# A change to a kernel

A Trainium2 kernel in raw Bass. Each change is traced through the code before it is run; then its result is given, and at the end why.

## The inputs

From the reference program:

~~~python
kernel_name = 'mk_flamingo_gated_d1_seqx_r4_356c52'
~~~

The reference program's inputs, by name, type and shape:

~~~text
x: float32 [32, 128, 512]
ctx_2048: float32 [32, 128, 512]
g_xattn: float32 [1]
g_ffn: float32 [1]
L0_xattn_q_w: float32 [512, 512]
L0_xattn_q_b: float32 [512]
L0_xattn_k_w: float32 [512, 512]
L0_xattn_k_b: float32 [512]
L0_xattn_v_w: float32 [512, 512]
L0_xattn_v_b: float32 [512]
L0_xattn_k_img_w: float32 [512, 512]
L0_xattn_k_img_b: float32 [512]
L0_xattn_v_img_w: float32 [512, 512]
L0_xattn_v_img_b: float32 [512]
L0_xattn_o_w: float32 [512, 512]
L0_xattn_o_b: float32 [512]
L0_xattn_norm_q_w: float32 [512]
L0_xattn_norm_k_w: float32 [512]
L0_xattn_norm_k_img_w: float32 [512]
L0_ffn_W_fc: float32 [2048, 512]
L0_ffn_W_proj: float32 [512, 2048]
~~~

## The kernel

This version passes the check below. Parts that the changes do not touch are left out, as marked.

~~~python
from contextlib import ExitStack
import concourse.bass as bass
from concourse import mybir
F32 = mybir.dt.float32
F16 = mybir.dt.float16
BF16 = mybir.dt.bfloat16
ALU = mybir.AluOpType
ACT = mybir.ActivationFunctionType
AX = mybir.AxisListType
P = 128
LN_EPS = 1e-5
QK_EPS = 1e-6
FFN_EPS = 2.0 ** -23
TINY = 1e-30
GROUP = 64
TERNARY_CLIP = 1.001171767711639404296875e-08
X_SCALE = 2.0 ** 10
W_MAX = 2.0 ** 10
W_SUM = 2.0 ** 15
C_MAX = 2.0 ** 14
QK_SCALE = 2.0 ** 10
V_SCALE = 2.0 ** -18
LOG_P_SCALE = 9.70406052783923
R_MAX = 181.0
def gated_cross_attention_kernel(nc, x, ctx_t, gains, wq_t, wk_t, wv_t, wo_t, q_b, k_b, o_b, norm_q, norm_k, v_b,
                                 w_fc_t, w_proj_t, out):
    NT = x.shape[0]
    D = x.shape[2]
    C = D // P
    HID = w_fc_t.shape[2]
    M = HID // P
    HD = 32
    H = D // HD
    J = 4
    NG = NT // J
    R = 2 * P
    UP = 4
    LAG = 4
    NU = HID * D // (P * 512)
    HALVES = 11
    TD = 3
    TABS = 4
    TAHEAD = 3
    PR = 3
    assert C == 4 and M == 4 * UP and H == 16 and NT % J == 0
    stack = ExitStack()
    with stack:
        def sb(name, shape, dt=F32):
            return stack.enter_context(nc.sbuf_tensor(name, shape, dt))
        def sem(name):
            return stack.enter_context(nc.semaphore(name))
        def sems(name, n):
            return [sem(f"{name}{i}") for i in range(n)]
        score_pair = stack.enter_context(nc.psum_tensor("score_pair", [P, 1024], F32))
        score_ps = [score_pair[:, 0:512], score_pair[:, 512:1024]]
        score_ps += [stack.enter_context(nc.psum_tensor(f"score_ps{i}", [P, 512], F32)) for i in (2, 3)]
        k_ps, q_ps, v_ps = score_ps[0:3]
        up_pair = stack.enter_context(nc.psum_tensor("up_pair", [P, 1024], F32))
        up_ps, up_b = up_pair[:, 0:512], up_pair[:, 512:1024]
        mix_pair = stack.enter_context(nc.psum_tensor("mix_pair", [P, 1024], F32))
        mix_ps, tr_a = mix_pair[:, 0:512], mix_pair[:, 512:1024]
        o_ps = tr_a
        fc_ps = mix_ps[:, 512 - 8 * NU:512]
        pv_ps = [bank[:, 0:8 * (HD + 1)].rearrange("p (b u d) -> p b u d", b=2, d=HD + 1) for bank in (mix_ps, tr_a)]
        wide_ps = [pair[:, :].rearrange("p (b k) -> p b k", b=2)[:, :, 0:8 * (HD + 1)].rearrange("p b (u c) -> p b u c", u=4)
                   for pair in (mix_pair, score_pair)]
# ... lines 67 to 72 left out
        minus_half = sb("minus_half", [P, 2])
        group_mean = sb("group_mean", [P, P], BF16)
        gain_in = sb("gain_in", [P, 2])
        gain = sb("gain", [P, 2])
# ... lines 77 to 138 left out
        kt_hi, kt_lo = kt[:, 0, :], kt[:, 1, :]
        warm_rows = w_hi[0][:, 0, 0:384]
        v_both = sb("v_both", [P, H, 2 * (HD + 1)], F16)
        v_hi, v_lo = v_both[:, :, 0:HD + 1], v_both[:, :, HD + 1:2 * (HD + 1)]
# ... lines 143 to 180 left out
        gain_in_ready, qb_in_ready, kb_in_ready, nq_in_ready, nk_in_ready, ob_in_ready, vb_in_ready = (
            sem(n) for n in ("gain_in_ready", "qb_in_ready", "kb_in_ready", "nq_in_ready", "nk_in_ready", "ob_in_ready",
                             "vb_in_ready"))
        stage_in = sems("stage_in", 6)
        w_top_spread, w_top_ready, w_scale_ready, w_hi_ready = (
            sem(n) for n in ("w_top_spread", "w_top_ready", "w_scale_ready", "w_hi_ready"))
        w_top_part = sems("w_top_part", 4)
        w_lo_ready = sems("w_lo_ready", 4)
# ... lines 189 to 200 left out
        dve_step = sem("dve_step")
        xt_first_ready, v_scale_ready = sem("xt_first_ready"), sem("v_scale_ready")
        ln1_ready, ln1_rstd_ready, xn_ready, xt_done, xhi_ready, xlo_ready, xt_in = (
            sem(n) for n in ("ln1_ready", "ln1_rstd_ready", "xn_ready", "xt_done", "xhi_ready", "xlo_ready", "xt_in"))
# ... lines 205 to 235 left out
        def need(eng, s, n):
            if n > 0:
                eng.wait_ge(s, n)
        def piece(t, f):
            return UP * t - 2 * UP + f
        def pairs_before(g, j):
            return 2 * g + j // 2 - 1
        def last_slot(t):
            return t == NT - 1
        def ternary_place(p):
            if p < NU // 2:
                return w1[:, p // 2, p % 2 * 1024:(p % 2 + 1) * 1024]
            return w2[:, 2 * p - NU:2 * p - NU + 2, :].rearrange("p m d -> p (m d)")
        def ternary_stage(b):
            if b < 2:
                return 4 + b, 1
            return (b - 2, 2) if b < 6 else (b - 4, 3)
        @block.sync
        def _(sp):
            def load_x(t, b):
                need(sp, x1_ready, t - 3)
                sp.dma_start(x_sb[b][:, :], x[bass.ds(t, 1), :, :]).then_inc(x_in[b], 16)
            def load_context(t, par):
                if t == 2:
                    sp.wait_ge(ctx_part_ready, 1)
                    sp.wait_ge(k_done, 1)
                    sp.wait_ge(v_done, 1)
                need(sp, clo_ready, t - 2)
                sp.dma_start(ctx_sb[par][:, :], ctx_t[bass.ds(t, 1), :, :]).then_inc(ctx_in[par], 16)
            def load_weight(s, w):
                sp.dma_start(stage[s], w).then_inc(stage_in[s], 16)
            def load_small(dst, src, done):
                sp.dma_start(dst[:, :], src).then_inc(done, 16)
# ... lines 269 to 278 left out
            def chunks(tile):
                return tile[:, :, :].rearrange("p s (c n) -> p (s c) n", c=C)
            def flat(rows):
                return rows[:, :, :].rearrange("p s d -> p (s d)")
            def transpose_x(t):
                sp.wait_ge(xlo_ready, t)
                sp.wait_ge(q_done, t)
                sp.dma_start_transpose(chunks(xt), flat(x_rows)).then_inc(xt_in, 16)
            def transpose_q(t):
                sp.wait_ge(qlo_ready, t + 1)
                need(sp, s_done, t)
                sp.dma_start_transpose(chunks(qt), flat(q_rows)).then_inc(qt_in, 16)
            def transpose_k(t):
                sp.wait_ge(klo_ready, t + 1)
                need(sp, s_done, t)
                sp.dma_start_transpose(chunks(kt), flat(k_rows)).then_inc(kt_in, 16)
            def transpose_x1(t):
                sp.wait_ge(flo_ready, t + 1)
                if t == 0:
                    sp.wait_ge(abs_ready, 2)
                    sp.wait_ge(sign_ready, 2)
                need(sp, up_done, 2 * UP * (t // 2 - 1))
                sp.dma_start_transpose(ft[t // 2 % 2][:, :, t % 2 * P:(t % 2 + 1) * P], flat(x1_rows)).then_inc(ft_in, 16)
            def transpose_p(t, b):
                n = 4 * t + b
                sp.wait_ge(plo_ready, n + 1)
                if b == 0:
                    need(sp, alo_ready, t)
                else:
                    need(sp, pv_done, n - 3)
                sp.dma_start_transpose(chunks(pt[b]), flat(p_rows[n % PR])).then_inc(pt_in[b], 16)
            def transpose_at(t):
                sp.wait_ge(alo_ready, t + 1)
                need(sp, o_done, t)
                sp.dma_start_transpose(chunks(at), flat(at_rows)).then_inc(at_in, 16)
            def store(t, i):
                sp.wait_ge(out_ready, t + 1)
                sp.dma_start(out[bass.ds(t, 1), :, :], out_sb[i % 2][:, :]).then_inc(out_free[i % 2], 16)
            def store_half(i):
                cols = slice(i * (D // 2), (i + 1) * (D // 2))
                sp.wait_ge(out_ready, NT + i)
                sp.dma_start(out[NT - 1, :, cols], out_sb[1][:, cols]).then_inc(out_free[1], 16)
            def last_transposes():
                t = NT - 1
                for b in range(4):
                    transpose_p(t, b)
                transpose_x1(t - 1)
                store(NT - LAG - 2, (NT - 2) % LAG)
                transpose_at(t)
                store(NT - LAG - 1, (NT - 1) % LAG)
                transpose_x1(t)
# ... lines 330 to 452 left out
            for i in range(2):
                sp.wait_ge(out_free[i], 16 * (NT // 2 + 1 + i))
        @block.tensor
        def _(pe):
            def first_rows():
                pe.wait_ge(consts_ready, 5)
                pe.wait_ge(xn_ready, 1)
                for c in range(C):
                    last = nc.tensor.transpose(tr_a[:, c * P:(c + 1) * P], xn[:, c * P:(c + 1) * P], ident[:, :])
                last.then_inc(xt_done, 1)
            def project(dst, hi, lo, w, done):
                for c in range(C):
                    col = slice(c * P, (c + 1) * P)
                    nc.tensor.matmul(dst[:, :], hi[:, col], w_hi[w][:, c, :], start=(c == 0), stop=False)
                    nc.tensor.matmul(dst[:, :], hi[:, col], w_lo[w][:, c, :], start=False, stop=False)
                    last = nc.tensor.matmul(dst[:, :], lo[:, col], w_hi[w][:, c, :], start=False, stop=(c == C - 1))
                last.then_inc(done, 1)
            def project_first(dst, rows, w, done):
                pe.wait_ge(stage_in[w], 16)
                for c in range(C):
                    last = nc.tensor.matmul(dst[:, :], rows[:, c * P:(c + 1) * P], stage[w][:, c * D:(c + 1) * D],
                                            start=(c == 0), stop=(c == C - 1))
                last.then_inc(done, 1)
            def first_query():
                pe.wait_ge(xt_first_ready, 1)
                project_first(q_ps, xt_first, 0, q_done)
            def first_key():
                pe.wait_ge(ctx_in[0], 16)
                project_first(k_ps, ctx_sb[0], 1, k_done)
            def first_value():
                pe.wait_ge(ctx_in[0], 16)
                project_first(v_ps, ctx_sb[0], 2, v_done)
            def spread(dst, column, done, eye=ident):
                nc.tensor.matmul(dst[:, 0:P], column.to_broadcast([P, P]), eye[:, :], start=True, stop=True).then_inc(done, 1)
            def ffn_up(g, j, f, dst, banks=2):
                t, i, n = J * g + j, (j // 2 + 1) % 2, UP * (j % 2) + f
                if n == 0:
                    pe.wait_ge(ft_in, 16 * t)
                need(pe, relu_ready, piece(t, f) - banks + 1)
                if piece(t, f) == 0:
                    pe.wait_ge(tern_ready, NU // 2)
                    pe.wait_ge(raw_ready, HALVES)
                if t == J and f == 0:
                    pe.wait_ge(tscale_ready, 2 * NU)
                if f == 1 and j % 2 == 0 and g < NG:
                    need(pe, hms_ready, pairs_before(g, j))
                for u in range(2):
                    m = 2 * n + u
                    half = slice(u * R, (u + 1) * R)
                    for c in range(C):
                        w = w1[:, c, m * P:(m + 1) * P]
                        nc.tensor.matmul(dst[:, half], w, ft[i][:, c, :], start=(c == 0), stop=False)
                        last = nc.tensor.matmul(dst[:, half], w, ft[i][:, C + c, :], start=False, stop=(c == C - 1))
                last.then_inc(up_done, 1)
            def ffn_down(t, blocks, dst, cols=slice(0, 512)):
                i = t // 2 % 2
                if 0 in blocks and dst is mix_ps:
                    pe.wait_ge(attn_ready, min(2 * NT, 2 * (t + LAG) + 2))
                for m in blocks:
                    if (t % 2 == 0 or t > NT - LAG) and m % 2 == 0:
                        pe.wait_ge(hlo_ready, UP * (t - t % 2) + m // 2 + 1)
                    if t == 0:
                        pe.wait_ge(tern_ready, (NU + m) // 2 + 1)
                    row = slice(m * R + t % 2 * P, m * R + t % 2 * P + P)
                    nc.tensor.matmul(dst[:, cols], ht_hi[i][:, row], w2[:, m, cols], start=(m == 0), stop=False)
                    last = nc.tensor.matmul(dst[:, cols], ht_lo[i][:, row], w2[:, m, cols], start=False, stop=(m == M - 1))
                    if m == M - 1:
                        last.then_inc(down_done, 1)
            def down_after(ready, n, t, blocks, dst, cols=slice(0, 512)):
                pe.wait_ge(ready, n)
                ffn_down(t, blocks, dst, cols)
            def square_sums(t):
                pe.wait_ge(hsum_ready, 2 * UP * (t // 2 + 1))
                pe.wait_ge(relu_ready, UP * (t + 2))
                for i in range(2):
                    nc.tensor.matmul(up_ps[:, i:i + 1], hh_sum[:, i * P:(i + 1) * P], ones_col[:, :], start=True,
                                     stop=True).then_inc(hss_done, 1)
            def square_sums_split(t):
                if t == 2:
                    pe.wait_ge(ones_b_ready, 1)
                pe.wait_ge(hpart_ready[3], t // 2)
                pe.wait_ge(relu_ready, UP * (t + 2))
                for i in range(2):
                    for n in range(3):
                        last = nc.tensor.matmul(up_ps[:, i:i + 1], hh_parts[:, n, i * P:(i + 1) * P], ones_b[:, 0:1],
                                                start=(n == 0), stop=(n == 2))
                    last.then_inc(hss_done, 1)
            def group_sum(n, dst):
                nc.tensor.matmul(dst, group_mean[:, :], abs_w[n // 2 % TABS][:, n % 2 * 512:(n % 2 + 1) * 512], start=True,
                                 stop=True).then_inc(gsum_done, 1)
            def ternary_pair(p, t=0):
                if p == 0:
                    pe.wait_ge(ctx_top_ready, 2)
                pe.wait_ge(abs_ready, p + 1)
                need(pe, raw_ready, p)
                group_sum(2 * p, up_ps)
                group_sum(2 * p + 1, up_b)
                if p < NU // 2:
                    need(pe, attn_ready, 2 * t - 1)
                    for k in range(8):
                        last = nc.tensor.matmul(fc_ps[:, 16 * p + 2 * k:16 * p + 2 * k + 2], abs_w[p % TABS][:, k * P:(k + 1) * P],
                                                group_mean[:, 0:P:GROUP], start=True, stop=True)
                    last.then_inc(fc_cols, 1)
            def ternary_half(n):
                pe.wait_ge(abs_ready, n // 2 + 1)
                pe.wait_ge(tscale_ready, n)
                group_sum(n, up_b)
            def scores(t):
                pe.wait_ge(qt_in, 16 * t + 16)
                pe.wait_ge(kt_in, 16 * t + 16)
                pe.wait_ge(qraw_ready, t + 1)
                pe.wait_ge(kraw_ready, t + 1)
                pe.wait_ge(vlo_ready, t + 1)
                need(pe, plo_ready, 4 * t)
                need(pe, attn_ready, 2 * t)
                for u in range(4):
                    col = slice(u * P, (u + 1) * P)
                    for n, (q, k) in enumerate(((qt_hi, kt_hi), (qt_hi, kt_lo), (qt_lo, kt_hi))):
                        for b in range(4):
                            row = slice(b * HD, (b + 1) * HD)
                            last = nc.tensor.matmul(score_ps[b][:, col], q[row, col], k[row, col], start=(n == 0),
                                                    stop=(n == 2))
                last.then_inc(s_done, 1)
            def values(t):
                need(pe, x1_ready, t)
                need(pe, out_ready, t - LAG)
                if t == 0:
                    pe.wait_ge(attn_set, 2)
                    pe.wait_ge(setup_dve, 1)
                if t == 2:
                    pe.wait_ge(fc_top_ready, 1)
                for b in range(4):
                    pe.wait_ge(pt_in[b], 16 * t + 16)
                    for u in range(4):
                        h = 4 * u + b
                        q = slice(u * P, (u + 1) * P)
                        dst = pv_ps[b // 2][:, b % 2, u, :]
                        nc.tensor.matmul(dst, pt[b][:, 0, q], v_hi[:, h, :], start=True, stop=False)
                        nc.tensor.matmul(dst, pt[b][:, 0, q], v_lo[:, h, :], start=False, stop=False)
                        last = nc.tensor.matmul(dst, pt[b][:, 1, q], v_hi[:, h, :], start=False, stop=True)
                    last.then_inc(pv_done, 1)
            def wide_values(t, banks):
                if 0 in banks:
                    need(pe, x1_ready, t)
                    need(pe, out_ready, t - LAG)
                for b in banks:
                    pe.wait_ge(pt_in[b], 16 * t + 16)
                    if b == 2:
                        pe.wait_ge(kraw_ready, t + 2)
                    if b == 3:
                        pe.wait_ge(qraw_ready, t + 2)
                    for u in range(4):
                        h = 4 * u + b
                        q = slice(u * P, (u + 1) * P)
                        dst = wide_ps[b // 2][:, b % 2, u, :]
                        nc.tensor.matmul(dst, pt[b][:, 0, q], v_both[:, h, :], start=True, stop=False)
                        last = nc.tensor.matmul(dst[:, 0:HD + 1], pt[b][:, 1, q], v_hi[:, h, :], start=False, stop=True)
                    last.then_inc(pv_done, 1)
            def project_out(t):
                if t == 0:
                    pe.wait_ge(w_lo_ready[3], 1)
                pe.wait_ge(ctx_top_ready, min(NT, t + 3))
                pe.wait_ge(at_in, 16 * t + 16)
                project(o_ps, at_hi, at_lo, 3, o_done)
            def spread_context(t, dst):
                if t == 0:
                    pe.wait_ge(consts_ready, 5)
                else:
                    pe.wait_ge(w_top_ready, 4)
                pe.wait_ge(ctx_part_ready, t + 1)
                spread(dst, ctx_part[:, :], ctx_spread, ident_b)
            def spread_fc_top():
                pe.wait_ge(fc_top_part, 1)
                spread(mix_ps, fc_top[:, :], fc_top_spread)
            def spread_weight(s, dst):
                pe.wait_ge(w_top_part[s], 1)
                if s == 0:
                    pe.wait_ge(ctx_top_ready, 1)
                else:
                    pe.wait_ge(w_top_ready, s)
                spread(dst, w_top[:, s:s + 1], w_top_spread)
            def constant_row():
                pe.wait_ge(vb_ready, 1)
                pe.wait_ge(xt_first_ready, 1)
                pe.wait_ge(stage_in[3], 16)
                for c in range(C):
                    last = nc.tensor.matmul(tr_a[:, :], vb_wide[:, c, :], stage[3][:, c * D:(c + 1) * D], start=(c == 0),
                                            stop=(c == C - 1))
                last.then_inc(wov_done, 1)
            def next_keys(t):
                pe.wait_ge(plo_ready, 4 * t + 1)
                pe.wait_ge(clo_ready, t + 1)
                if t == 0:
                    pe.wait_ge(w_lo_ready[1], 1)
                project(k_ps, ct_hi, ct_lo, 1, k_done)
            def next_queries(t):
                pe.wait_ge(plo_ready, 4 * t + 2)
                pe.wait_ge(xt_in, 16 * t + 16)
                if t == 0:
                    pe.wait_ge(w_lo_ready[0], 1)
                project(q_ps, xt_hi, xt_lo, 0, q_done)
            def next_values(t):
                pe.wait_ge(plo_ready, 4 * t + 3)
                if t == 0:
                    pe.wait_ge(w_lo_ready[2], 1)
                project(v_ps, ct_hi, ct_lo, 2, v_done)
            def next_context(t):
                pe.wait_ge(attn_ready, 2 * t + 2)
                pe.wait_ge(ctx_part_ready, t + 3)
                spread(tr_a, ctx_part[:, :], ctx_spread, ident_b)
            def warm(n, t=0):
                pe.wait_ge(w_hi_ready, 1)
                need(pe, attn_ready, 2 * t - 1)
                for _ in range(n):
                    nc.tensor.matmul(mix_ps[:, 0:384], group_mean[:, :], warm_rows, start=True, stop=True)
            def slot(t):
                s = t - 1
                g, j = s // J, s % J
                more = not last_slot(t)
                scores(t)
                ffn_down(s - LAG, range(4, 12), mix_ps)
                ffn_down(s - LAG, range(12, 15), mix_ps)
                project_out(s)
                if more:
                    next_keys(t)
                if s % 2 == 0:
                    square_sums_split(s - LAG)
                ffn_up(g, j, 0, up_b)
                if more:
                    next_queries(t)
                ffn_down(s - LAG, range(15, 16), mix_ps)
                if more:
                    ffn_up(g, j, 1, up_ps)
                    next_values(t)
                wide_values(t, (0, 1))
                wide_values(t, (2, 3))
                ffn_up(g, j, 2, up_b)
                if more:
                    ffn_up(g, j, 3, up_ps)
                if t + 2 < NT:
                    next_context(t)
                ffn_down(s + 1 - LAG, range(0, 4 if more else 16), mix_ps)
            def last_piece(n):
                ffn_up(NG, n // UP, n % UP, score_ps[1 + n % 3], 3)
            first_rows()
            spread_context(0, up_b)
            spread_weight(0, up_b)
            first_query()
            spread_weight(1, up_b)
            first_key()
            spread_weight(2, up_b)
            first_value()
            spread_weight(3, up_ps)
            spread_context(1, up_ps[:, P:2 * P])
            ternary_pair(0)
            constant_row()
            scores(0)
            next_queries(0)
            next_keys(0)
            values(0)
            ternary_pair(1, 1)
            next_context(0)
            ternary_pair(2, 1)
            next_values(0)
            ternary_pair(3, 1)
            warm(5, 1)
            warm(5, 1)
            warm(4, 1)
            scores(1)
            ternary_pair(4, 1)
            project_out(0)
            next_keys(1)
            next_queries(1)
            next_values(1)
            values(1)
            ternary_pair(5, 2)
            ternary_pair(6, 2)
            next_context(1)
            scores(2)
            ternary_pair(7, 2)
            project_out(1)
            spread_fc_top()
            next_keys(2)
            next_queries(2)
            next_values(2)
            values(2)
            ternary_pair(8)
            warm(5, 3)
            warm(6, 3)
            warm(6, 3)
            warm(4, 3)
            ternary_pair(9)
            next_context(2)
            ternary_pair(10)
            scores(3)
            ffn_up(0, 2, 0, up_ps, 1)
            project_out(2)
            next_keys(3)
            ternary_half(22)
            next_queries(3)
            ternary_half(23)
            ffn_up(0, 2, 1, up_ps, 1)
            ternary_half(24)
            ffn_up(0, 2, 2, up_ps, 1)
            ternary_half(25)
            values(3)
            ternary_half(26)
            warm(6, 4)
            next_context(3)
            next_values(3)
            ffn_up(0, 2, 3, up_ps, 1)
            warm(6, 4)
            ffn_up(0, 3, 0, up_ps, 1)
            ternary_half(27)
            scores(4)
            ffn_up(0, 3, 1, up_ps, 1)
            warm(4, 4)
            project_out(3)
            ternary_half(28)
            next_keys(4)
            next_queries(4)
            ternary_half(29)
            ffn_up(0, 3, 2, up_ps, 1)
            next_values(4)
            ternary_half(30)
            values(4)
            ffn_up(0, 3, 3, up_ps, 1)
            next_context(4)
            ternary_half(31)
            ffn_down(0, range(0, 4), mix_ps)
            ffn_down(0, range(4, 12), mix_ps)
            scores(5)
            project_out(4)
            ffn_up(1, 0, 0, up_b)
            square_sums(0)
            ffn_up(1, 0, 1, up_ps)
            next_keys(5)
            next_queries(5)
            ffn_down(0, range(12, 15), mix_ps)
            ffn_down(0, range(15, 16), mix_ps)
            next_values(5)
            values(5)
            ffn_up(1, 0, 2, up_b)
            ffn_up(1, 0, 3, up_ps)
            next_context(5)
            ffn_down(1, range(0, 4), mix_ps)
            for t in range(6, NT - 1):
                slot(t)
            t, s, g = NT - 1, NT - 2, NG - 1
            scores(t)
            ffn_down(s - LAG, range(4, 12), mix_ps)
            ffn_up(g, 2, 0, up_b)
            ffn_down(s - LAG, range(12, 15), mix_ps)
            ffn_down(s - LAG, range(15, 16), mix_ps)
            square_sums(s - LAG)
            project_out(s)
            ffn_up(g, 2, 1, up_ps)
            down_after(plo_ready, 4 * t + 1, t - LAG, range(0, 4), k_ps)
            ffn_down(t - LAG, range(4, 8), k_ps)
            ffn_down(t - LAG, range(8, 12), k_ps)
            ffn_up(g, 2, 2, up_b)
            values(t)
            ffn_down(t - LAG, range(12, 16), k_ps)
            ffn_up(g, 2, 3, up_ps)
            ffn_up(g, 3, 0, up_b)
            ffn_up(g, 3, 1, up_ps)
            ffn_down(NT - 3, range(0, 4), mix_ps)
            project_out(t)
            ffn_down(NT - 3, range(4, 8), mix_ps)
            down_after(out_ready, NT - LAG, NT - LAG, range(0, 4), k_ps)
            ffn_up(g, 3, 2, up_b)
            ffn_up(g, 3, 3, up_ps)
            ffn_down(NT - LAG, range(4, 8), k_ps)
            last_piece(0)
            last_piece(1)
            last_piece(2)
            ffn_down(NT - LAG, range(8, 12), k_ps)
            last_piece(3)
            square_sums(NT - LAG)
            ffn_down(NT - 3, range(8, 12), mix_ps)
            last_piece(4)
            last_piece(5)
            last_piece(6)
            down_after(x1_ready, NT, NT - 2, range(0, 4), tr_a)
            ffn_down(NT - LAG, range(12, 16), k_ps)
            ffn_down(NT - 3, range(12, 16), mix_ps)
            last_piece(7)
            ffn_down(NT - 2, range(4, 8), tr_a)
            ffn_down(NT - 2, range(8, 12), tr_a)
            ffn_down(NT - 2, range(12, 16), tr_a)
            down_after(out_ready, NT - LAG + 1, NT - 1, range(0, 16), k_ps, slice(0, D // 2))
            square_sums(NT - 2)
            down_after(relu_ready, UP * NT - 1, NT - 1, range(0, 16), score_ps[1], slice(D // 2, D))
        @block.scalar
        def _(act):
            def copy_hi(dst, src, done, scale=1.0):
                nc.scalar.activation(dst, src, ACT.Copy, scale=scale).then_inc(done, 1)
            def x_first():
                act.wait_ge(xt_done, 1)
                copy_hi(xt_first, tr_a[:, :], xt_first_ready)
            def x_hi(t):
                act.wait_ge(xn_ready, t + 1)
                need(act, xt_in, 16 * (t - 1))
                copy_hi(x_rows[:, 0, :], xn[:, :], xhi_ready)
            def q_hi(t):
                act.wait_ge(qrms_ready, t + 1)
                need(act, qt_in, 16 * t)
                nc.scalar.activation(q_rows[:, 0, :], q_raw[:, :], ACT.Identity, scale=q_rms[:, :]).then_inc(qhi_ready, 1)
            def k_hi(t):
                act.wait_ge(kw_ready, t + 1)
                act.wait_ge(krms_ready, t + 1)
                need(act, kt_in, 16 * t)
                nc.scalar.activation(k_rows[:, 0, :], k_weighted[:, :], ACT.Identity,
                                     scale=k_rms[:, :]).then_inc(khi_ready, 1)
            def context_hi(t, par):
                act.wait_ge(ctx_scale_ready, t + 1)
                need(act, v_done, t)
                nc.scalar.activation(ct_hi[:, :], ctx_sb[par][:, :], ACT.Identity,
                                     scale=ctx_scale[:, :]).then_inc(chi_ready, 1)
            def square_sum(t, raw, raw_ready, total, done, other, others):
                act.wait_ge(raw_ready, t + 1)
                need(act, done, t)
                need(act, other, others)
                nc.scalar.activation(square_out[:, :], raw[:, :], ACT.Square,
                                     accum_out=total[:, :]).then_inc(done, 1)
            def v_hi_of(t):
                act.wait_ge(v_done, t + 1)
                need(act, pv_done, 4 * t)
                if t == 0:
                    act.wait_ge(v_scale_ready, 1)
                    nc.scalar.activation(v_hi[:, :, 0:HD], v_ps[:, :].rearrange("p (h d) -> p h d", d=HD), ACT.Identity,
                                         scale=v_scale_first[:, :]).then_inc(vhi_ready, 1)
                    return
                copy_hi(v_hi[:, :, 0:HD], v_ps[:, :].rearrange("p (h d) -> p h d", d=HD), vhi_ready, V_SCALE)
            def relu(g, j, f, src):
                k = piece(J * g + j, f)
                if k == 0:
                    act.wait_ge(ffn_consts, 1)
                act.wait_ge(up_done, k + 1)
                need(act, hlo_ready, k - 2)
                need(act, hh_ready, k - 2)
                nc.scalar.activation(h_sb[k % 3][:, :], src[:, :], ACT.Relu, scale=relu_scale[:, :]).then_inc(relu_ready, 1)
            def halves(g, j, f):
                k, n = piece(J * g + j, f), UP * (j % 2) + f
                act.wait_ge(relu_ready, k + 1)
                nc.scalar.activation(ht_hi[(j // 2 + 1) % 2][:, n * 512:(n + 1) * 512], h_sb[k % 3][:, :],
                                     ACT.Square).then_inc(hhi_ready, 1)
                act.wait_ge(hhi_ready, k + 1)
                nc.scalar.activation(h_sb[k % 3][:, :], h_sb[k % 3][:, :], ACT.Square).then_inc(h_ready, 1)
            def late_squares(t):
                halves(t // J, t % J, 3)
                squares(t // J, t % J, 3)
            def squares(g, j, f):
                k, n = piece(J * g + j, f), UP * (j % 2) + f
                act.wait_ge(h_ready, k + 1)
                if n == 0:
                    need(act, hss_done, 2 * pairs_before(g, j))
                    dst = hh_sum
# ... lines 911 to 914 left out
            def ternary_source(p):
                return stage[ternary_stage(p // 2)[0]][:, p % 2 * 1024:(p % 2 + 1) * 1024]
            def ternary_abs(p):
                s, loads = ternary_stage(p // 2)
                act.wait_ge(stage_in[s], 16 * loads)
                need(act, tern_ready, p - TABS + 1)
                nc.scalar.activation(abs_w[p % TABS][:, :], ternary_source(p), ACT.Abs, scale=2.0).then_inc(abs_ready, 1)
            def ternary_sign(p):
                s, loads = ternary_stage(p // 2)
                act.wait_ge(stage_in[s], 16 * loads)
                nc.scalar.activation(ternary_place(p), ternary_source(p), ACT.Sign).then_inc(sign_ready, 1)
            def ternary(p):
                if p < NU:
                    ternary_abs(p)
                    ternary_sign(p)
            def raw_scale(p):
                act.wait_ge(gsum_done, 2 * p + 2)
                need(act, tsigned_ready, p - TD + 1)
                need(act, tmask_ready, p - TD + 1)
                copy_hi(t_scale[p % TD][:, :], up_pair[:, :], raw_ready)
            def normed_hi(t):
                act.wait_ge(x1n_ready, t + 1)
                need(act, ft_in, 16 * t)
                copy_hi(x1_rows[:, 0, :], x1n[:, :], fhi_ready)
            def exps(t, b):
                if t == 0:
                    act.wait_ge(exp_scale_ready, 1)
                act.wait_ge(bias_ready, 4 * t + b + 1)
                for u in range(4):
                    rows = score_ps[b][:, u * P:(u + 1) * P]
                    last = nc.scalar.activation(rows, rows, ACT.Exp, scale=exp_scale[:, :],
                                                bias=exp_bias[:, 4 * b + u:4 * b + u + 1])
                last.then_inc(exp_ready, 1)
            def probs_hi(t, b):
                act.wait_ge(exp_ready, 4 * t + b + 1)
                n = 4 * t + b
                if n >= PR:
                    act.wait_ge(pt_in[(n - PR) % 4], 16 * ((n - PR) // 4 + 1))
                copy_hi(p_rows[n % PR][:, 0, :], score_ps[b][:, :], phi_ready)
            def gains_of():
                act.wait_ge(gain_in_ready, 16)
                nc.scalar.activation(gain[:, :], gain_in[:, :], ACT.Tanh).then_inc(gain_ready, 1)
            def weight_sum(s):
                act.wait_ge(stage_in[s], 16)
                nc.scalar.activation(w_lo[s][:, :, :].rearrange("p c n -> p (c n)"), stage[s], ACT.Abs,
                                     accum_out=w_top[:, s:s + 1]).then_inc(w_top_part[s], 1)
            def weight_hi(s):
                act.wait_ge(w_scale_ready, s + 1)
                nc.scalar.activation(w_hi[s][:, :, :].rearrange("p c n -> p (c n)"), stage[s], ACT.Identity,
                                     scale=w_scale[:, s:s + 1]).then_inc(w_hi_ready, 1)
            def softmax(t):
                for b in range(4):
                    exps(t, b)
                    probs_hi(t, b)
            def attention_hi(t):
                act.wait_ge(attn_ready, 2 * t + 2)
                need(act, at_in, 16 * t)
                copy_hi(at_rows[:, 0, :], attn[:, :], ahi_ready)
            def key_squares(t):
                square_sum(t, k_raw, kraw_ready, k_ss, kss_ready, qss_ready, t)
            def query_squares(t):
                square_sum(t, q_raw, qraw_ready, q_ss, qss_ready, kss_ready, t + 1)
            def values_low(t, i):
                act.wait_ge(pv_done, 4 * t + 2 * i + 2)
                if t == 6:
                    act.wait_ge(tern_ready, NU)
                need(act, attn_sum, 2 * (t - 6))
                nc.scalar.activation(pv_lo[:, i], wide_ps[i][:, :, :, HD + 1:2 * HD + 1], ACT.Copy).then_inc(pv_lo_ready, 1)
# ... lines 983 to 1281 left out
        def _(dve):
            def sub_lo(dst, src, hi, hi_ready, n, done):
                dve.wait_ge(hi_ready, n)
                nc.vector.tensor_tensor(dst, src, hi, ALU.subtract).then_inc(done, 1)
# ... lines 1286 to 1295 left out
            def x_stats(t, b, times):
                dve.wait_ge(x_in[b], 16 * times)
                need(dve, xn_ready, t)
                row_stats(x_sb[b][:, :], ln1_raw, ln1_mv, ln1_in, ln1_ready, t)
            def context_max(t, par, times):
                dve.wait_ge(ctx_in[par], 16 * times)
                need(dve, ctx_spread, t)
                nc.vector.tensor_reduce(ctx_part[:, :], ctx_sb[par][:, :], AX.X, ALU.max,
                                        apply_absolute_value=True).then_inc(ctx_part_ready, 1)
            def context_top(t, spread=tr_a):
                dve.wait_ge(ctx_spread, t + 1)
                need(dve, ctx_step_ready, 3 * t - 1)
                nc.vector.tensor_reduce(ctx_top[:, :], spread[:, 0:P], AX.X, ALU.max).then_inc(ctx_top_ready, 1)
            def output_scale(par, top):
                return nc.vector.tensor_scalar(o_unscale[par][:, :], top[:, :], TINY, o_unscale0[:, :], ALU.max, ALU.mult)
# ... lines 1311 to 1329 left out
            def x_lo(t):
                need(dve, xt_in, 16 * (t - 1))
                sub_lo(x_rows[:, 1, :], xn[:, :], x_rows[:, 0, :], xhi_ready, t, xlo_ready)
            def q_lo(t):
                dve.wait_ge(qhi_ready, t + 1)
                need(dve, qt_in, 16 * t)
                nc.vector.scalar_tensor_tensor(out=q_rows[:, 1, :], in0=q_raw[:, :], scalar=q_rms[:, :],
                                               in1=q_rows[:, 0, :], op0=ALU.mult, op1=ALU.subtract).then_inc(qlo_ready, 1)
            def k_lo(t):
                dve.wait_ge(khi_ready, t + 1)
                need(dve, kt_in, 16 * t)
                nc.vector.scalar_tensor_tensor(out=k_rows[:, 1, :], in0=k_weighted[:, :], scalar=k_rms[:, :],
                                               in1=k_rows[:, 0, :], op0=ALU.mult, op1=ALU.subtract).then_inc(klo_ready, 1)
            def context_lo(t, par):
                dve.wait_ge(chi_ready, t)
                dve.wait_ge(ctx_scale_ready, t + 1)
                need(dve, v_done, t)
                nc.vector.scalar_tensor_tensor(out=ct_lo[:, :], in0=ctx_sb[par][:, :], scalar=ctx_scale[:, :],
                                               in1=ct_hi[:, :], op0=ALU.mult, op1=ALU.subtract).then_inc(clo_ready, 1)
            def q_out(t):
                dve.wait_ge(q_done, t + 1)
                if t == 0:
                    dve.wait_ge(qb_in_ready, 16)
                need(dve, qlo_ready, t)
                nc.vector.scalar_tensor_tensor(out=q_raw[:, :], in0=q_ps[:, :],
                                               scalar=q_unscale[:, :] if t else 1.0 / X_SCALE, in1=qb_sb[:, :],
                                               op0=ALU.mult, op1=ALU.add).then_inc(qraw_ready, 1)
            def k_out(t):
                dve.wait_ge(k_done, t + 1)
                if t == 0:
                    dve.wait_ge(kb_in_ready, 16)
                need(dve, klo_ready, t)
                nc.vector.scalar_tensor_tensor(out=k_raw[:, :], in0=k_ps[:, :],
                                               scalar=k_unscale[:, :] if t else 1.0, in1=kb_sb[:, :],
                                               op0=ALU.mult, op1=ALU.add).then_inc(kraw_ready, 1)
            def v_lo_of(t):
                dve.wait_ge(vhi_ready, t + 1)
                if t == 0:
                    dve.wait_ge(v_scale_ready, 1)
                need(dve, pv_done, 4 * t)
                nc.vector.scalar_tensor_tensor(out=v_lo[:, :, 0:HD], in0=v_ps[:, :].rearrange("p (h d) -> p h d", d=HD),
                                               scalar=V_SCALE if t else v_scale_first[:, :], in1=v_hi[:, :, 0:HD], op0=ALU.mult,
                                               op1=ALU.subtract).then_inc(vlo_ready, 1)
            def ffn_out(g, j, src):
                dve.wait_ge(down_done, J * g + j - LAG + 1)
                dve.wait_ge(hgain_ready, pairs_before(g, j))
                dve.wait_ge(out_free[j % 2], 16 * (2 * g - 1 + j // 2))
                nc.vector.scalar_tensor_tensor(out=out_sb[j % 2][:, :], in0=src[:, :], scalar=h_gain[:, j % 2:j % 2 + 1],
                                               in1=x1[j][:, :], op0=ALU.mult, op1=ALU.add).then_inc(out_ready, 1)
            def last_out(i):
                cols = slice(i * (D // 2), (i + 1) * (D // 2))
                dve.wait_ge(down_done, NT + i)
                dve.wait_ge(hgain_ready, NT // 2)
                dve.wait_ge(out_free[1], 16 * (NT // 2))
                nc.vector.scalar_tensor_tensor(out=out_sb[1][:, cols], in0=score_ps[i][:, cols], scalar=h_gain[:, 1:2],
                                               in1=x1[3][:, cols], op0=ALU.mult, op1=ALU.add).then_inc(out_ready, 1)
            def hidden_mean_square(g, j):
                n = pairs_before(g, j)
                dve.wait_ge(hss_done, 2 * n)
                nc.vector.tensor_scalar(h_ms[:, :], up_ps[:, 0:2], ms_scale[:, :], FFN_EPS, ALU.mult,
                                        ALU.add).then_inc(hms_ready, 1)
# ... lines 1391 to 1404 left out
            def ternary_mask(p):
                dve.wait_ge(tscale_ready, 2 * p + 2)
                if p < NU // 2:
                    dve.wait_ge(fc_cols, p + 1)
                nc.vector.tensor_tensor(abs_w[p % TABS][:, :], abs_w[p % TABS][:, :], t_scale[p % TD][:, :],
                                        ALU.is_gt).then_inc(tmask_ready, 1)
            def ternary_clip(p):
                dve.wait_ge(raw_ready, p + 1)
                nc.vector.tensor_scalar(t_scale[p % TD][:, :], t_scale[p % TD][:, :], TERNARY_CLIP, None,
                                        ALU.max).then_inc(tscale_ready, 2)
            def ternary_half(n):
                p = n // 2
                dve.wait_ge(gsum_done, n + 1)
                need(dve, tsigned_ready, p - TD + 1)
                need(dve, tmask_ready, p - TD + 1)
                nc.vector.tensor_scalar(t_scale[p % TD][:, n % 2 * 512:(n % 2 + 1) * 512], up_b, TERNARY_CLIP, None,
                                        ALU.max).then_inc(tscale_ready, 1)
            def ternary_signed(p):
                dve.wait_ge(sign_ready, p + 1)
                dve.wait_ge(tscale_ready, 2 * p + 2)
                nc.vector.tensor_tensor(ternary_place(p), ternary_place(p), t_scale[p % TD][:, :], ALU.mult).then_inc(tsigned_ready, 1)
            def ternary_final(p):
                dve.wait_ge(tsigned_ready, p + 1)
                dve.wait_ge(tmask_ready, p + 1)
                nc.vector.tensor_tensor(ternary_place(p), ternary_place(p), abs_w[p % TABS][:, :], ALU.mult).then_inc(tern_ready, 1)
            def normed_lo(t):
                need(dve, ft_in, 16 * t)
                sub_lo(x1_rows[:, 1, :], x1n[:, :], x1_rows[:, 0, :], fhi_ready, t + 1, flo_ready)
# ... lines 1433 to 1444 left out
            def probs_lo(t, b):
                n = 4 * t + b
                if n >= PR:
                    dve.wait_ge(pt_in[(n - PR) % 4], 16 * ((n - PR) // 4 + 1))
                rows = p_rows[n % PR]
                sub_lo(rows[:, 1, :], score_ps[b][:, :], rows[:, 0, :], phi_ready, n + 1, plo_ready)
            def x1_out(t, j):
                dve.wait_ge(o_done, t + 1)
                dve.wait_ge(xb_ready, t + 1)
                need(dve, out_ready, t - LAG + 1)
                nc.vector.scalar_tensor_tensor(out=x1[j][:, :], in0=o_ps[:, :], scalar=o_unscale[t % 3][:, :], in1=x_sb[j][:, :],
                                               op0=ALU.mult, op1=ALU.add).then_inc(x1_ready, 1)
            def x1_stats(t, j):
                dve.wait_ge(x1_ready, t + 1)
                need(dve, x1n_ready, t)
                row_stats(x1[j][:, :], ln2_raw, ln2_mv, ln2_in, ln2_ready, t)
            def attention(t, i):
                inv = p_inv[:, 8 * i:8 * i + 8].rearrange("p (b u) -> p b u", u=4)
                dve.wait_ge(pv_done, 4 * t + 2 * i + 2)
                nc.vector.reciprocal(inv, pv_ps[i][:, :, :, HD]).then_inc(pinv_ready, 1)
                dve.wait_ge(pinv_ready, 2 * t + i + 1)
                need(dve, ahi_ready, t)
                nc.vector.tensor_tensor(attn[:, :].rearrange("p (u i b d) -> p i b u d", u=4, i=2, b=2)[:, i],
                                        pv_ps[i][:, :, :, 0:HD], inv.unsqueeze(3).to_broadcast([P, 2, 4, HD]),
                                        ALU.mult).then_inc(attn_ready, 1)
# ... lines 1470 to 1483 left out
            def chain(ins):
                step[0] += 1
                ins.then_inc(dve_step, 1)
                dve.wait_ge(dve_step, step[0])
            def weight_max(s):
                dve.wait_ge(stage_in[s], 16)
                nc.vector.tensor_reduce(w_top[:, s:s + 1], stage[s], AX.X, ALU.max,
                                        apply_absolute_value=True).then_inc(w_top_part[s], 1)
            def weight_scale(s, spread):
                dve.wait_ge(w_top_spread, s + 1)
                nc.vector.tensor_reduce(w_top_all[:, s:s + 1], spread[:, 0:P], AX.X, ALU.max).then_inc(w_top_ready, 1)
                dve.wait_ge(w_top_ready, s + 1)
                nc.vector.tensor_scalar(w_step[:, s:s + 1], w_top_all[:, s:s + 1], TINY, 1.0 / (W_MAX if s == 1 else W_SUM), ALU.max,
                                        ALU.mult).then_inc(w_step_ready, 1)
                dve.wait_ge(w_step_ready, s + 1)
                nc.vector.reciprocal(w_scale[:, s:s + 1], w_step[:, s:s + 1]).then_inc(w_scale_ready, 1)
            def weight_lo(s):
                dve.wait_ge(w_scale_ready, s + 1)
                dve.wait_ge(w_hi_ready, s + 1)
                nc.vector.scalar_tensor_tensor(out=w_lo[s][:, :, :].rearrange("p c n -> p (c n)"), in0=stage[s],
                                               scalar=w_scale[:, s:s + 1],
                                               in1=w_hi[s][:, :, :].rearrange("p c n -> p (c n)"), op0=ALU.mult,
                                               op1=ALU.subtract).then_inc(w_lo_ready[s], 1)
            def output_constants():
                dve.wait_ge(gain_ready, 1)
                chain(nc.vector.tensor_tensor(tmp_c[:, 0:1], w_step[:, 2:3], w_step[:, 3:4], ALU.mult))
                chain(nc.vector.tensor_scalar(o_unscale0[:, :], tmp_c[:, 0:1], gain[:, 0:1], 1.0 / (V_SCALE * C_MAX), ALU.mult,
                                              ALU.mult))
                chain(output_scale(0, ctx_top0))
            def constant_row():
                dve.wait_ge(wov_done, 1)
                dve.wait_ge(gain_ready, 1)
                dve.wait_ge(ob_in_ready, 16)
                chain(nc.vector.tensor_tensor(o_const[:, :], tr_a[:, :], ob_in[:, :], ALU.add))
                chain(nc.vector.tensor_scalar(o_const[:, :], o_const[:, :], gain[:, 0:1], None, ALU.mult))
                nc.vector.memset(tmp_c[:, 2:3], 0.0).then_inc(setup_dve, 1)
            def next_rows(t):
                x_stats(t, t % 4, t // J + 1)
            def next_context(t):
                context_max(t, t % 2, t // 2 + 1)
# ... lines 1524 to 1534 left out
            def attention_lo(t):
                need(dve, at_in, 16 * t)
                sub_lo(at_rows[:, 1, :], attn[:, :], at_rows[:, 0, :], ahi_ready, t + 1, alo_ready)
            def score_tops(t):
                for b in range(4):
                    score_top(t, b)
            def ternary_products(p):
                ternary_signed(p)
                ternary_final(p)
# ... lines 1544 to 1583 left out
            def attention_constants():
                nc.vector.memset(ones_b[:, :], 1.0).then_inc(ones_b_ready, 1)
                nc.vector.memset(v_hi[:, :, HD:HD + 1], 1.0).then_inc(attn_set, 1)
                nc.vector.memset(v_lo[:, :, HD:HD + 1], 0.0).then_inc(attn_set, 1)
            def value_scale():
                dve.wait_ge(ctx_scale_ready, 1)
                dve.wait_ge(w_scale_ready, 3)
                nc.vector.tensor_scalar(v_scale_first[:, :], ctx_scale[:, :], w_scale[:, 2:3], V_SCALE, ALU.mult,
                                        ALU.mult).then_inc(v_scale_ready, 1)
            def key_unscale():
                dve.wait_ge(w_step_ready, 2)
                chain(nc.vector.tensor_scalar(k_unscale0[:, :], w_step[:, 1:2], 1.0 / C_MAX, None, ALU.mult))
            def query_unscale():
                dve.wait_ge(w_step_ready, 1)
                chain(nc.vector.tensor_scalar(q_unscale[:, :], w_step[:, 0:1], 1.0 / X_SCALE, None, ALU.mult))
            def value_bias():
                dve.wait_ge(vb_in_ready, 16)
                chain(nc.vector.tensor_copy(vb_wide, vb_col[:, :].unsqueeze(2).to_broadcast([P, C, P])))
                nc.vector.memset(tmp_c[:, 3:4], 0.0).then_inc(vb_ready, 1)
            def norm_top():
                dve.wait_ge(norms_ready, 1)
                chain(nc.vector.tensor_reduce(qk_top[:, :], qk_norm[:, :], AX.X, ALU.max, apply_absolute_value=True))
                chain(nc.vector.tensor_scalar(qk_top[:, :], qk_top[:, :], TINY, None, ALU.max))
                chain(nc.vector.reciprocal(qk_inv[:, :], qk_top[:, :]))
                nc.vector.tensor_scalar(qk_norm[:, :], qk_norm[:, :], qk_inv[:, :], QK_SCALE, ALU.mult,
                                        ALU.mult).then_inc(qkn_ready, 1)
            def exp_scale_of():
                unit = float(HD) ** -0.5 / QK_SCALE ** 2
                chain(nc.vector.tensor_scalar(minus_scale[:, :], qk_top[:, :], -unit, None, ALU.mult))
                nc.vector.tensor_scalar(exp_scale[:, :], qk_top[:, :], unit, None, ALU.mult).then_inc(exp_scale_ready, 1)
            def fc_top_of():
                dve.wait_ge(fc_cols, NU // 2)
                nc.vector.tensor_reduce(fc_top[:, :], fc_ps, AX.X, ALU.max).then_inc(fc_top_part, 1)
            def constants():
                nc.vector.memset(ones_col[:, :], 1.0).then_inc(consts_ready, 1)
                nc.vector.memset(minus_half[:, :], -0.5).then_inc(consts_ready, 1)
                chain(nc.vector.memset(group_mean[:, :], 0.0))
                nc.vector.memset(group_mean[0:GROUP, 0:GROUP], 0.5 / GROUP).then_inc(consts_ready, 1)
                nc.vector.memset(group_mean[GROUP:P, GROUP:P], 0.5 / GROUP).then_inc(consts_ready, 1)
                nc.vector.memset(tmp_c[:, 0:1], 0.0).then_inc(out_free[0], 16)
                nc.vector.memset(tmp_c[:, 1:2], 0.0).then_inc(out_free[1], 16)
# ... lines 1625 to 1882 left out
            hidden_mean_square(NG, 2)
            ffn_out(NG, 2, tr_a)
            last_out(0)
            last_out(1)
# ... lines 1887 to 1898 left out
            def rms(t, ss, ss_ready, ms, ms_ready, scale, out_rms, done, used):
                count, before = t + 1, t
                pool.wait_ge(consts_ready, 5)
                pool.wait_ge(ss_ready, count)
                need(pool, used, before)
                nc.gpsimd.tensor_scalar(ms[:, :], ss[:, :], scale ** -2 / D, QK_EPS * scale ** -2, ALU.mult,
                                        ALU.add).then_inc(ms_ready, 1)
                pool.wait_ge(ms_ready, count)
                nc.gpsimd.tensor_tensor(out_rms[:, :], ms[:, :], minus_half[:, 0:1], ALU.pow).then_inc(done, 1)
            def x_norm(t, b):
                if t == 1:
                    pool.wait_ge(xt_done, 1)
                elif t > 1:
                    pool.wait_ge(xlo_ready, t - 1)
                norm_rows(t, x_sb[b][:, :], ln1_in, ln1_ready, ln1_rstd, ln1_rstd_ready, xn[:, :], xn_ready)
            def q_norm(t):
                rms(t, q_ss, qss_ready, q_ms, qms_ready, QK_SCALE, q_rms, qrms_ready, qlo_ready)
            def k_weight(t):
                if t == 0:
                    pool.wait_ge(qkn_ready, 1)
                pool.wait_ge(kraw_ready, t + 1)
                need(pool, klo_ready, t)
                nc.gpsimd.tensor_tensor(k_weighted[:, :], k_raw[:, :], qk_norm[:, :], ALU.mult).then_inc(kw_ready, 1)
            def k_rms_of(t):
                rms(t, k_ss, kss_ready, k_ms, kms_ready, 1.0, k_rms, krms_ready, klo_ready)
# ... lines 1924 to 1952 left out
            def x1_norm(t, j):
                need(pool, flo_ready, t)
                norm_rows(t, x1[j][:, :], ln2_in, ln2_ready, ln2_rstd, ln2_rstd_ready, x1n[:, :], x1n_ready)
            def rows_plus_constant(t, j):
                if t == 0:
                    pool.wait_ge(setup_dve, 1)
                nc.gpsimd.tensor_tensor(x_sb[j][:, :], x_sb[j][:, :], o_const[:, :], ALU.add).then_inc(xb_ready, 1)
# ... lines 1960 to 1989 left out
            def identity():
                nc.gpsimd.memset(ident[:, :], 0.0).then_inc(zeros_ready, 1)
                pool.wait_ge(zeros_ready, 1)
                nc.gpsimd.affine_select(out=ident[:, :], in_=ident[:, :], compare_op=ALU.not_equal, fill=1.0, base=0,
                                        pattern=[[-1, P]], channel_multiplier=1).then_inc(ident_ready, 1)
                pool.wait_ge(ident_ready, 1)
                nc.gpsimd.tensor_scalar(ident_b[:, :], ident[:, :], 1.0, 1.0, ALU.mult, ALU.mult).then_inc(consts_ready, 1)
            def norm_product():
                pool.wait_ge(nq_in_ready, 16)
                pool.wait_ge(nk_in_ready, 16)
                nc.gpsimd.tensor_tensor(qk_norm[:, :], qk_norm[:, :], nk_in[:, :], ALU.mult).then_inc(norms_ready, 1)
# ... lines 2001 to 2105 left out
def kernel(x, ctx_2048, g_xattn, g_ffn, L0_xattn_q_w, L0_xattn_q_b, L0_xattn_k_w, L0_xattn_k_b, L0_xattn_v_w,
# ... lines 2107 to 2111 left out
    def chunks(w_t):
        return np.ascontiguousarray(w_t.reshape(-1, P, w_t.shape[1]).transpose(1, 0, 2))
    def rows(v):
        return np.ascontiguousarray(np.broadcast_to(np.asarray(v).reshape(1, -1), (P, np.asarray(v).size)))
# ... lines 2116 to 2131 left out
    args = {n: nc.dram_tensor(f"in_{n}", a.shape, mybir.dt.from_np(a.dtype), kind="ExternalInput").ap()
            for n, a in ins.items()}
    out = nc.dram_tensor("out", x.shape, F32, kind="ExternalOutput").ap()
# ... lines 2135 to 2138 left out
~~~

## The check

Each version is built for the chip and then run in the instruction-level simulator with its race detector on. The run must end, and the outputs must be finite and agree with the reference within bounds. A version can fail by a data race, a semaphore race, a deadlock, NaN or inf, wrong values, a read of memory that it has not written, or a refusal by the build. The simulator fills memory that was never written with NaN and refuses most reads of bytes that still belong to an earlier tile.

## Change 1, to the kernel above

~~~diff
--- before.py
+++ after.py
@@ -660,6 +660,11 @@
                 pe.wait_ge(attn_ready, 2 * t + 2)
                 pe.wait_ge(ctx_part_ready, t + 3)
                 spread(tr_a, ctx_part[:, :], ctx_spread, ident_b)
+            def warm_output_bank(n):
+                pe.wait_ge(w_hi_ready, 1)
+                pe.wait_ge(xt_first_ready, 1)
+                for _ in range(n):
+                    nc.tensor.matmul(tr_a[:, 0:384], group_mean[:, :], warm_rows, start=True, stop=True)
             def warm(n, t=0):
                 pe.wait_ge(w_hi_ready, 1)
                 need(pe, attn_ready, 2 * t - 1)
@@ -707,6 +712,7 @@
             ternary_pair(0)
             constant_row()
             scores(0)
+            warm_output_bank(38)
             next_queries(0)
             next_keys(0)
             values(0)
~~~

### Trace

1. Hunk 1 adds `warm_output_bank(n)` on PE. It waits `w_hi_ready` >= 1 and `xt_first_ready` >= 1, then issues n matmuls into `tr_a[:, 0:384]` from `group_mean` and `warm_rows` (`w_hi[0][:, 0, 0:384]`), with no increment. Hunk 2 calls it with n = 38 between `scores(0)` and `next_queries(0)`.

2. Is each operand legal and written? The output is 384 fp32 columns, 1536 bytes, inside the 2 KiB bank `mix_pair[:, 512:1024]`. The operands equal those of `warm`. `group_mean` is complete after `consts_ready` 5, which PE awaited in `first_rows`. `w_hi[0]` is written by `weight_hi(0)`, which increments `w_hi_ready`. Whether `weight_hi(0)` is the first such call on ACT is in left-out lines; the first consumer, `next_queries(0)`, uses w = 0, which fits that. `warm(5, 1)` later relies on the same count. Legality closes; the first-increment question rests on the unprinted ACT order.

3. Can the new waits hang? `xt_first_ready` 1 was already met in `first_query`. `w_hi_ready` 1 needs `w_scale_ready` 1, from `w_top_spread` 1, issued by PE in `spread_weight(0, up_b)` long before. If ACT places `weight_hi(0)` after `softmax(0)`, that needs `s_done` 1, which `scores(0)` has already posted. No cycle appears in the printed lines.

4. Who uses `tr_a` up to this call? `first_rows` transposes into it; ACT's `x_first` copies it out and posts `xt_first_ready`. Then PE `constant_row` waits `xt_first_ready` 1, runs four matmuls into `tr_a[:, :]` and posts `wov_done`. DVE `constant_row` waits `wov_done` 1, `gain_ready` 1 and `ob_in_ready` 16, then runs `tensor_tensor(o_const, tr_a[:, :], ob_in, ALU.add)`, and after two chained steps posts `setup_dve` 1. The next PE write in the old code was `values(0)`, through `pv_ps[1]`, a view of `tr_a`.

5. Is the first reader covered? Yes: `xt_first_ready` 1 says ACT is finished with the transposed x. That wait protects only the tenant before `constant_row`.

6. Is the second reader, DVE's add over all 512 columns, covered? Before the change `values(0)` had `pe.wait_ge(setup_dve, 1)` ahead of its first write. The new matmuls come before `values(0)` and do not wait for `setup_dve`. PE queue order puts them after `constant_row`'s matmuls, which says nothing about the DVE read.

7. Could `scores(0)` imply the read indirectly? Its waits are `qt_in` 16, `kt_in` 16, `qraw_ready` 1, `kraw_ready` 1, `vlo_ready` 1; counts of 0 are skipped by `need`. On DVE these reach back to `q_out(0)`, `k_out(0)`, `q_lo(0)`, `k_lo(0)`, `v_lo_of(0)`. None has `wov_done` or `setup_dve` as a source. Only DVE program order, with `constant_row` placed ahead of one of them, could give the edge; that order is left out. The add also depends on `stage_in[3]`, `gain_ready` and `ob_in_ready`, none needed for the first scores, so placing it behind the q, k and v work is natural. The printed semaphores give no edge.

8. Following the collision: trip 0 of the 38 writes columns 0:384 with `start=True`, overwriting the row product. Trips 19 and 37 write the same place, so PE keeps the bank busy for a long stretch. Should DVE's add start then, both engines are on one bank in all quadrants. The Trainium skill's PSUM page says a TensorE write against a VectorE read of one bank and quadrant raises a collision and is not arbitrated. A later read would also find warm-up values in `o_const`.

9. Remaining places: `values(0)` writes `tr_a` with `start=True` per group on the same engine after the warm matmuls, and the skill gives matmuls program-order completion, so no residue enters. `scores(0)` uses the `score_ps` banks, and `next_queries(0)` writes `score_ps[1]`; neither is `mix_pair`. `fc_ps` is columns 384:512 of the other bank, so `ternary_pair(0)`'s columns survive. These close.

10. Weighing: operands, waits and later tenants are sound. The unguarded item is the write to `tr_a` against DVE `constant_row`'s read, whose release semaphore `setup_dve` is awaited only afterwards. Only the unseen DVE order could save it. The forecast is a reported data race on `tr_a`, ahead of any wrong `o_const` in the output.

Verdict before the run: it fails with a data race (chance of passing: 22 in 100).

### Result

The version failed with a data race.

~~~text
PsumBankConflict: PSUM bank conflict (core 0): DVE READ(mix_pair) and the earlier PE WRITE(mix_pair) both use PSUM bank 7, partitions 0-31, and nothing orders them: the earlier instruction is PE instruction #122 and engine DVE is only synchronized with PE instructions through #84.
Prior Instruction I-1282 :  PE Matmult out=[dt.float32@mix_pair_set+512:[[1024, 128], [1, 384]]] in=[dt.float16@wq_hi_set:[[2048, 128], [1, 384]], dt.bfloat16@group_mean_set:[[128, 128], [1, 128]]] start_tensor_calc=True stop_tensor_calc=True tile_size=(128, 128) tile_position=(0, 0) 
Current Instruction I-13782 : DVE TensorTensor wait:S[ob_in_ready]>=16 out=[dt.float32@o_const_set:[[512, 128], [1, 512]]] in=[dt.float32@mix_pair_set+512:[[1024, 128], [1, 512]], dt.float32@x1_1_set:[[512, 128], [1, 512]]] op=AluOpType.add  update:S[dve_step]++1
~~~

## Trying a fix

Step 6 found this: PE instruction #122 is a `warm_output_bank` matmul into `mix_pair_set+512`, and I-13782 is DVE `constant_row`'s add of that bank into `o_const`. A repair can put `setup_dve` before the first new matmul, since `xt_first_ready` guards only the earlier tenant.

~~~diff
--- before.py
+++ after.py
@@ -663,5 +663,5 @@
             def warm_output_bank(n):
                 pe.wait_ge(w_hi_ready, 1)
-                pe.wait_ge(xt_first_ready, 1)
+                pe.wait_ge(setup_dve, 1)
                 for _ in range(n):
                     nc.tensor.matmul(tr_a[:, 0:384], group_mean[:, :], warm_rows, start=True, stop=True)
~~~

`setup_dve` follows the add through `chain`, so the bank is free when the matmuls start; PE already awaited `xt_first_ready` in `first_query`. The risk is a cycle through the left-out DVE order. Counting PE matmuls, #84 is the last of `scores(0)`, and the add was synchronized no further, so it needs nothing from the matmuls now held back. That makes a deadlock unlikely. Chance of passing: 94 in 100.

The patched version passed the check.

The pass confirms that `setup_dve` orders the reported read before all 38 new matmuls and that the earlier wait closes no cycle; the patched version was not run on a chip. The patch cures the fault and keeps the loop, its bank and its count. It gives up any overlap of these matmuls with the add, and also with the second chained step and the memset that posts `setup_dve`. The printed lines show no other place to mend.

## Why change 1 failed

The deciding rule is in the Trainium skill's PSUM page: two engines on one bank and quadrant need ordering, whatever bytes they touch. Before the change `values(0)` was the bank's next writer, and its wait for `setup_dve` protected the read. A chip could be harmed: overlap raises a collision and corrupts reads, and even without overlap an earlier warm write replaces the first 384 columns of the product feeding `o_const` (not run on a chip).

The trace in hindsight. Step 6 decided it and holds, and so does step 7's finding that the printed waits of `scores(0)` carry no edge from DVE's read. Steps 7 and 10 were wrong to name DVE's order as the only one that could give the edge: on Pool `rows_plus_constant(0)` waits for `setup_dve` too, so placing it ahead of the query or key norms would also have given one. Both orders are left out, and the message settles them: DVE's add already came after PE instruction #84, the last of `scores(0)`, so `scores(0)` cannot have waited for the add, and nothing orders the add against the new matmuls. Step 2's doubt about which `weight_hi` comes first on ACT was not the reported failure, and the patched version passes with the same `w_hi_ready` 1 wait at that place.

To carry over. When filler matmuls are added between a PSUM bank's producer and its next known writer, check that a wait or a chain of waits orders them after every reader of the latest product in the columns they overwrite, and before or after every reader of the bank's other columns in the same quadrants, not only after the reader of an earlier tenant.
